# A change to a kernel

A Trainium2 kernel in raw Bass. Each change is traced through the code before it is run; then its result is given, and at the end why.

## The inputs

From the reference program:

~~~python
kernel_name = 'mk_gnn_ffn_d2_gnn_r8_39edf8'
~~~

The reference program's inputs, by name, type and shape:

~~~text
x: float32 [6250, 256]
src: int32 [106250]
dst: int32 [106250]
edge_attr3_1x1: float32 [106250, 1, 1]
L0_gnn_W: float32 [256, 256]
L0_gnn_w_att_src: float32 [1, 4, 64]
L0_gnn_w_att_dst: float32 [1, 4, 64]
L0_ffn_gamma: float32 [256]
L0_ffn_beta: float32 [256]
L0_ffn_Wr: float32 [256, 8]
L0_ffn_br: float32 [8]
L0_ffn_W1: float32 [8, 256, 512]
L0_ffn_b1: float32 [8, 512]
L0_ffn_W2: float32 [8, 512, 256]
L0_ffn_b2: float32 [8, 256]
L1_gnn_W: float32 [256, 256]
L1_gnn_attn_l: float32 [8, 32]
L1_gnn_attn_r: float32 [8, 32]
L1_ffn_Wr: float32 [256, 8]
L1_ffn_br: float32 [8]
L1_ffn_W1: float32 [8, 256, 512]
L1_ffn_b1: float32 [8, 512]
L1_ffn_W2: float32 [8, 512, 256]
L1_ffn_b2: float32 [8, 256]
L1_ffn_gamma: float32 [256]
L1_ffn_beta: float32 [256]
~~~

## The kernel

This version passes the check below. Parts that the changes do not touch are left out, as marked.

~~~python
import concourse.bass as bass
from concourse import mybir
import math
from contextlib import ExitStack, contextmanager
F32 = mybir.dt.float32
BF16 = mybir.dt.bfloat16
F32R = mybir.dt.float32r
I32 = mybir.dt.int32
U32 = mybir.dt.uint32
ALU = mybir.AluOpType
ACT = mybir.ActivationFunctionType
AX = mybir.AxisListType
# ... lines 13 to 16 left out
P = 128
KD = D // P
TILES = 832
CH = 16
CHUNKS = TILES // CH
RING = 4
# ... lines 23 to 50 left out
ROWS_OF_TILE = 256
# ... lines 52 to 64 left out
SCHEDULE = ({
    "dve": {-8: ["one_hot"], -4: ["scan_1"], -2: ["carries"], -1: ["bring", "carry_on"], 0: ["scan_2"],
            1: ["ce_1"], 2: ["scan_3"], 3: ["sum_0", "backward"], 4: ["leaky_0"], 5: ["meet", "ce_2"],
            7: ["scan_4", "ce_3"], 9: ["sum_1"], 10: ["leaky_1"], 11: ["diff", "ce_4"],
            12: ["ce_5", "weights"]},
# ... lines 70 to 72 left out
}, {
    "dve": {-8: ["one_hot"], -4: ["scan_1"], -2: ["carries"], -1: ["bring", "carry_on"],
            1: ["scan_2", "ce_1"], 2: ["scan_3"], 3: ["sum_0"], 4: ["backward", "leaky_0"],
            5: ["meet", "ce_2"], 7: ["scan_4", "ce_3"], 9: ["sum_1", "leaky_1", "diff", "ce_4", "ce_5"],
            11: ["weights"]},
# ... lines 78 to 81 left out
class Kernel:
# ... lines 83 to 90 left out
    def sb(self, name, shape, dt=F32):
        return self.stack.enter_context(self.nc.sbuf_tensor(name, shape, dt))
# ... lines 93 to 107 left out
def emit(nc, a):
    k = Kernel(nc, a)
    with k.root:
        k.ps = k.root.enter_context(nc.psum_tensor("ps", [P, 8, 512], F32))
# ... lines 112 to 183 left out
def begin(k):
    nc, a, H = k.nc, k.a, HEADS[0]
    x = a["x"]
    W = D + 2 * H
    S = lambda name: k.sem(f"begin_{name}")
# ... lines 189 to 194 left out
    with k.phase():
# ... lines 196 to 219 left out
        psT = [k.ps[:, u, 0:KD * P].rearrange("p (h n) -> p h n", h=KD) for u in range(3)]
        psO = [k.ps[:, 3 + u, 0:W] for u in range(3)]
        psW = k.ps[:, 6, 0:512].rearrange("p (h n) -> p h n", h=KD)
        psA = k.ps[:, 7, 0:KD * 2 * H].rearrange("p (h n) -> p h n", h=KD)
        view = lambda ap: ap.rearrange("(g p) e -> p g e", p=G)
        loads = [(dT[:, :, :], view(a["dst_t"])), (prevT[:, :, :], view(a["dst_prev_t"])),
                 (nextT[:, :, :], view(a["dst_next_t"])), (dE[:, :], a["dst_e"]),
                 (n0E[:, :], a["n0"].to_broadcast([P, TILES])), (n0raw[:, :], a["n0"]),
# ... lines 228 to 230 left out
        with nc.Block() as block:
# ... lines 232 to 286 left out
            def _(dve):
# ... lines 288 to 310 left out
                def rows(g):
# ... lines 312 to 314 left out
                    for b, n in blocks(g):
                        nc.vector.tensor_scalar(xb[0:n, u, b, :], xb[0:n, u, b, :], mv[0:n, u, b, 0:1], mv[0:n, u, b, 1:2],
                                                ALU.subtract, ALU.mult).then_inc(S("normed"), 1)
# ... lines 318 to 324 left out
                def prep_2():
                    prep_step(nc.vector.tensor_tensor(pen[:, :, :], dT[:, :, :], prevT[:, :, :], ALU.not_equal), 3)
                    prep_step(nc.vector.tensor_scalar(pen[:, :, :], pen[:, :, :], -BIG, None, ALU.mult), 4)
                def prep_3():
                    prep_step(nc.vector.tensor_tensor(penr[:, :, :], dT[:, :, :], nextT[:, :, :], ALU.not_equal), 5)
                    prep_step(nc.vector.tensor_scalar(penr[:, :, :], penr[:, :, :], -BIG, None, ALU.mult), 6)
                def prep_4():
                    prep_step(nc.vector.tensor_tensor(relT[:, :, :], dT[:, :, :], firstT[:, :, :].to_broadcast([G, GT, P]), ALU.subtract), 7)
# ... lines 333 to 340 left out
                nc.vector.tensor_copy(wT[:, :, :], psW).then_inc(S("wT"), 1)
# ... lines 342 to 345 left out
                nc.vector.tensor_copy(wext[:, :, D:W], psA).then_inc(S("wext"), 1)
# ... lines 347 to 356 left out
            def _(pe):
                pe.wait_ge(S("w"), 48)
                for m in range(KD):
                    for h in range(KD):
                        last = nc.tensor.transpose(psW[:, m, h * P:(h + 1) * P], wsb[:, h, m * P:(m + 1) * P], k.ident[:, :])
                last.then_inc(S("wTp"), 1)
                pe.wait_ge(S("wT"), 1)
                for h in range(KD):
                    for m in range(KD):
                        last = nc.tensor.matmul(psA[:, h, :], wT[:, m, h * P:(h + 1) * P], attsb[:, m, :],
# ... lines 367 to 470 left out
def norm_rows(k, dve, tag, x, stats, mv, out, n, each=None, between=None):
    dve.wait_ge(k.sem(tag + "_rstd"), n)
    for b in range(x.shape[1]):
        last = k.nc.vector.tensor_scalar(out[:, b, :], x[:, b, :], mv[:, b, 0:1], mv[:, b, 1:2], ALU.subtract, ALU.mult)
# ... lines 475 to 487 left out
def table1(k):
    nc, a, H = k.nc, k.a, HEADS[1]
    W = D + 2 * H
    S = lambda name: k.sem(f"tab_{name}")
# ... lines 492 to 513 left out
    psT = [k.ps[:, u, 0:KD * P].rearrange("p (h n) -> p h n", h=KD) for u in range(3)]
    psO = [k.ps[:, 3 + u, 0:W] for u in range(3)]
    psW = k.ps[:, 6, 0:512].rearrange("p (h n) -> p h n", h=KD)
    psA = k.ps[:, 7, 0:KD * 2 * H].rearrange("p (h n) -> p h n", h=KD)
# ... lines 518 to 570 left out
    def vector(dve):
        nc.vector.memset(zpad[:, :], 0.0).then_inc(S("zpad"), 1)
        def sums(g):
# ... lines 574 to 576 left out
            for j in range(2):
                for b, n in enumerate(sizes[g]):
                    last = nc.vector.scalar_tensor_tensor(xb[0:n, u, b, :], ya[0:n, j, u, b, :], k.share[0:n, first_block[g] + b, j:j + 1],
                                                          xb[0:n, u, b, :], ALU.mult, ALU.add)
# ... lines 581 to 593 left out
        def rows(g):
# ... lines 595 to 601 left out
            for b in range(count):
                nc.vector.tensor_scalar(xn[0:n, g % TRING, b, :], xb[0:n, u, b, :], mv[0:n, u, b, 0:1], mv[0:n, u, b, 1:2],
                                        ALU.subtract, ALU.mult).then_inc(S("normed"), 1)
        dve.wait_ge(S("wTp"), 1)
        nc.vector.tensor_copy(wT[:, :, :], psW).then_inc(S("wT"), 1)
# ... lines 607 to 611 left out
        nc.vector.tensor_copy(wext[:, :, D:W], psA).then_inc(S("wext"), 1)
# ... lines 613 to 620 left out
    def tensor(pe):
        pe.wait_ge(S("w"), 32)
        pe.wait_ge(k.sem("ex_evicted"), NT)
        for m in range(KD):
            for h in range(KD):
                last = nc.tensor.transpose(psW[:, m, h * P:(h + 1) * P], wsb[:, h, m * P:(m + 1) * P], k.ident[:, :])
        last.then_inc(S("wTp"), 1)
        pe.wait_ge(S("wT"), 1)
        for h in range(KD):
            for m in range(KD):
                last = nc.tensor.matmul(psA[:, h, :], wT[:, m, h * P:(h + 1) * P], attsb[:, m, :],
# ... lines 632 to 667 left out
                pool.wait_ge(S(f"stored{u}"), 32 * (g // TRING))
            pool.sem_inc(S("pause"), 1)
            nc.gpsimd.tensor_copy(parts[0:n, u, 0:count, 0, :], value).then_inc(S("part0"), 1)
            pool.wait_ge(S("part0"), g + 1)
            nc.gpsimd.tensor_tensor(rest[0:n, u, 0:count, 0, :], value, parts[0:n, u, 0:count, 0, :], ALU.subtract).then_inc(S("rest0"), 1)
            pool.wait_ge(S("rest0"), g + 1)
            nc.gpsimd.tensor_copy(parts[0:n, u, 0:count, 1, :], rest[0:n, u, 0:count, 0, :]).then_inc(S("part1"), 1)
            pool.wait_ge(S("part1"), g + 1)
            nc.gpsimd.tensor_tensor(rest[0:n, u, 0:count, 1, :], rest[0:n, u, 0:count, 0, :], parts[0:n, u, 0:count, 1, :], ALU.subtract).then_inc(S("rest1"), 1)
            pool.wait_ge(S("rest1"), g + 1)
            nc.gpsimd.tensor_copy(parts[0:n, u, 0:count, 2, :], rest[0:n, u, 0:count, 1, :]).then_inc(S("parts"), 1)
        pool.wait_ge(S("pad"), 16)
    def scalar(act):
        def root(g):
            u, n, count = g % XRING, sizes[g][0], len(sizes[g])
            act.wait_ge(S("var"), g + 1)
            nc.scalar.activation(mv[0:n, u, 0:count, 1:2], mv[0:n, u, 0:count, 1:2], ACT.Sqrt, bias=k.eps[0:n, :]).then_inc(S("root"), 1)
        def turned(m):
            g, b = block_of[m]
            n = sizes[g][b]
            act.wait_ge(S("turned"), m + 1)
            if m >= 3:
                act.wait_ge(S("product"), m - 2)
            nc.scalar.copy(xt[:, m % 3, :, 0:n], psT[m % 3][:, :, 0:n]).then_inc(S("xt"), 1)
        def product(m):
            g, b = block_of[m]
            n, u = sizes[g][b], g % TRING
            act.wait_ge(S("product"), m + 1)
            if b == 0 and g >= TRING:
                act.wait_ge(S(f"stored{u}"), 32 * (g // TRING))
            nc.scalar.copy(tb[0:n, u, b, :], psO[m % 3][0:n, :]).then_inc(S("row"), 1)
        def clear(m):
            cols = slice(m * CLEAR, min(PADN, (m + 1) * CLEAR))
            if cols.start < PADN:
                nc.scalar.copy(k.acc[0:H, KD, cols], k.zero[0:H, :].to_broadcast([H, cols.stop - cols.start])).then_inc(S("cleared"), 1)
        root(0)
        root(1)
        for m, (g, b) in enumerate(block_of):
            if b == 0 and g + 2 < NGRP:
                root(g + 2)
            turned(m)
            clear(m)
            if m:
                product(m - 1)
        product(len(block_of) - 1)
    return sync, tensor, scalar, gpsimd, vector, early, first_x
def edges(k, layer):
    nc, a, H = k.nc, k.a, HEADS[layer]
    t = f"e{layer}"
    R = H * CH
    DH = D // H
    W = D + H
    S = lambda name: k.sem(f"edge{layer}_{name}")
    with k.phase():
        g = k.sb(t + "g", [P, RING, CH, W])
        relc = k.sb(t + "relc", [P, RING, CH])
        relrow = k.sb(t + "relrow", [P, RING, CH * P], BF16)
        pen = k.sb(t + "pen", [R, RING, P])
        penr = k.sb(t + "penr", [R, RING, P])
        edw = k.sb(t + "edw", [P, RING, CH, 3 * H], BF16)
        pt = k.sb(t + "pt", [P, CH * P], BF16)
        esrc = k.sb(t + "esrc", [P, R])
        ad = k.sb(t + "ad", [P, R])
        zz = k.sb(t + "zz", [P, 2, R])
        ll = k.sb(t + "ll", [P, 2, R])
        dd = k.sb(t + "dd", [P, R])
        wt = k.sb(t + "wt", [P, RING, R])
        wd = k.sb(t + "wd", [P, RING, R]) if layer == 0 else None
        scan1 = k.sb(t + "scan1", [R, P])
        scan2 = k.sb(t + "scan2", [R, P])
        scan3 = k.sb(t + "scan3", [R, P])
        scan4 = k.sb(t + "scan4", [R, P])
        FLAT = H * (CH + 1)
        cpen = k.sb(t + "cpen", [1, FLAT + 1])
        carry = k.sb(t + "carry", [1, FLAT])
        back = k.sb(t + "back", [1, FLAT])
        brought = k.sb(t + "brought", [1, R])
        later = k.sb(t + "later", [1, R])
        ce = k.sb(t + "ce", [1, 2, H])
        frow = k.sb(t + "frow", [1, 3 * P])
        onehot = k.sb(t + "onehot", [P, NSLOT, P])
        msg = k.sb(t + "msg", [P, NSLOT, D])
# ... lines 750 to 755 stand in the diff
        aggr = [ps[:, q, 0:3 * P].rearrange("p (s n) -> p s n", s=3) for q in range(NSLOT)]
        with nc.Block() as block:
            @block.gpsimd
            def _(pool):
                for c in range(CHUNKS):
                    u = c % RING
                    if c >= RING:
                        pool.wait_ge(S("chunk_done"), c - RING + 1)
                        pool.sem_inc(S("slot_taken"), 1)
                    for j in range(CH):
                        row = k.srcE[:, c * CH + j:c * CH + j + 1].bitcast(U32)
                        nc.gpsimd.indirect_dma_start(
                            g[:, u, j, :], None, k.rows, bass.IndirectOffsetOnAxis(ap=row, axis=0),
                        ).then_inc(S(f"gathered{u}"), 16)
            def gathered(eng, c, i, u):
                eng.wait_ge(S(f"gathered{u}"), i * (16 * CH) + 16 * CH)
            @block.sync
            def _(sp):
                def load(c, i, u, used=True):
                    _, at0 = nc.values_load_multi_w_load_instructions(
                        k.n0[0:1, bass.ds(c * CH, CH)], engines=[ENGINE.SP], min_val=0, max_val=N - 1,
                        skip_runtime_bounds_check_because="destinations are nodes, clamped at zero on the chip")
                    rows = c * CH
                    if used:
                        sp.wait_ge(S("weights"), c - (RING - 1))
                        sp.sem_inc(S("loads_free"), 1)
                    sem = S(f"loaded{u}")
                    sp.dma_start(relrow[:, u, :].rearrange("p (o n) -> p o n", o=1),
                                 k.reld[bass.ds(rows, CH), :].rearrange("(o t) e -> o (t e)", o=1).rearrange("(z o) n -> z o n", z=1).to_broadcast([P, 1, CH * P])).then_inc(sem, 16)
                    for h in range(H):
                        sp.dma_start(pen[h * CH:(h + 1) * CH, u, :], k.seg[bass.ds(rows, CH), :]).then_inc(sem, 16)
                        sp.dma_start(penr[h * CH:(h + 1) * CH, u, :], k.segr[bass.ds(rows, CH), :]).then_inc(sem, 16)
                    for j in range(CH):
                        sp.dma_start(edw[:, u, j, :], k.edst[bass.ds(at0[j], P), :]).then_inc(sem, 16)
                for c in range(CHUNKS):
                    load(c, c // RING, c % RING, used=c >= RING)
            LOADS = 16 * (1 + 2 * H + CH)
            def loaded(eng, i, u):
                eng.wait_ge(S(f"loaded{u}"), i * LOADS + LOADS)
            def act_scores(act, c, i, u):
                n = c + 1
                def first():
                    gathered(act, c, i, u)
                    act.wait_ge(S("zz0"), n)
                    nc.scalar.copy(hj(esrc[:, :]), g[:, u, :, D:W].rearrange("p j h -> p h j")).then_inc(S("esrc"), 1)
                def small():
                    nc.scalar.copy(relc[:, u, :], k.relE[:, bass.ds(c * CH, CH)]).then_inc(S("relc"), 1)
                    nc.scalar.copy(flat(cpen[:, 0:FLAT])[:, :, 1:CH + 1],
                                   k.single_row[0:1, bass.ds(c * CH, CH)].rearrange("o (z j) -> o z j", z=1).to_broadcast([1, H, CH])).then_inc(S("cpen"), 1)
                def expand():
                    act.wait_ge(S("expanded"), n * 4 + 4)
                    act.wait_ge(S("ce"), n * CE - (CE - 1))
                    nc.scalar.copy(hj(ad[:, :]), psA.rearrange("p (j h) -> p h j", h=H)).then_inc(S("ad"), 1)
                def exps():
                    act.wait_ge(S("diff"), n + 1)
                    nc.scalar.activation(wt[:, u, :], dd[:, :], ACT.Exp).then_inc(S("exp"), 1)
                def factor():
                    act.wait_ge(S("ce"), n * CE + 1)
                    ours = ce[:, 1, :].rearrange("o (h z) -> o h z", z=1).to_broadcast([1, H, DH])
                    nc.scalar.activation(frow[:, 0:D].rearrange("o (h d) -> o h d", h=H), ours, ACT.Exp)
                    nc.scalar.activation(frow[:, D:D + H], ce[:, 1, :], ACT.Exp).then_inc(S("frow"), 1)
                return {"first": first, "small": small, "expand": expand, "exps": exps, "factor": factor}
            def pe_scores(pe, c, i, u):
                n = c + 1
                def hold(name, value=None):
                    pe.wait_ge(S(name), n if value is None else value)
                    pe.sem_inc(S("pause"), 1)
                def turn():
                    hold("esrc")
                    nc.tensor.transpose(psX, esrc[:, :], k.ident[:, :]).then_inc(S("esrc_t"), 1)
                def last_row():
                    hold("scan1")
                    nc.tensor.transpose(flat(psFwd)[:, :, 1:CH + 1], scan1[:, P - 1:P], k.ident[0:R, 0:R]).then_inc(S("last_ps"), 1)
                def column():
                    hold("brought")
                    nc.tensor.matmul(psCol, brought[:, :], k.ones[0:1, :], start=True, stop=True).then_inc(S("col"), 1)
                def expand(x):
                    pe.wait_ge(S("pt"), n)
                    for j in range(x * CH // 4, (x + 1) * CH // 4):
                        for part in range(3):
                            last = nc.tensor.matmul(psA[:, j * H:(j + 1) * H], pt[:, j * P:(j + 1) * P], edw[:, u, j, part * H:(part + 1) * H],
                                                    start=(part == 0), stop=(part == 2))
                    last.then_inc(S("expanded"), 1)
                def first_row():
                    hold("scan3")
                    nc.tensor.transpose(flat(psBack)[:, :, 0:CH], scan3[:, 0:1], k.ident[0:R, 0:R]).then_inc(S("first_ps"), 1)
                def column2():
                    hold("later")
                    nc.tensor.matmul(psCol2, later[:, :], k.ones[0:1, :], start=True, stop=True).then_inc(S("col2"), 1)
                def running():
                    hold("scan4")
                    nc.tensor.transpose(psR, scan4[:, :], k.ident[0:R, 0:R]).then_inc(S("max_ps"), 1)
                def factor():
                    pe.wait_ge(S("frow"), n + 1)
                    for s in range(3):
                        last = nc.tensor.matmul(psF[:, s:s + 1], frow[:, s * P:(s + 1) * P], k.ones[0:1, :], start=True, stop=True)
                    last.then_inc(S("fac_ps"), 1)
                return {"turn": turn, "last_row": last_row, "column": column, "expand0": lambda: expand(0), "expand1": lambda: expand(1),
                        "expand2": lambda: expand(2), "expand3": lambda: expand(3), "first_row": first_row,
                        "column2": column2, "running": running, "factor": factor}
            CE = 5
            def dve_scores(dve, c, i, u):
                n = c + 1
                scan = nc.vector.tensor_tensor_scan
                def one_hot():
                    loaded(dve, i, u)
                    dve.wait_ge(S("expanded"), n * 4)
                    dve.sem_inc(S("pause"), 1)
                    nc.vector.tensor_scalar(pt[:, :], relrow[:, u, :], k.part[:, :], None, ALU.is_equal).then_inc(S("pt"), 1)
                def scan_1():
                    loaded(dve, i, u)
                    dve.wait_ge(S("esrc_t"), n)
                    scan(scan1[:, :], pen[:, u, :], psX, -BIG, ALU.add, ALU.max).then_inc(S("scan1"), 1)
                def carries():
                    dve.wait_ge(S("last_ps"), n)
                    dve.wait_ge(S("cpen"), n)
                    dve.wait_ge(S("carried"), n)
                    scan(carry[:, :], cpen[:, 0:FLAT], psFwd, -BIG, ALU.add, ALU.max).then_inc(S("carry"), 1)
                def bring():
                    dve.wait_ge(S("carry"), n)
                    nc.vector.tensor_copy(hj(brought[:, :]), flat(carry[:, :])[:, :, 0:CH]).then_inc(S("brought"), 1)
                def carry_on():
                    nc.vector.tensor_copy(flat(psFwd)[:, :, 0:1], flat(carry[:, :])[:, :, CH:CH + 1]).then_inc(S("carried"), 1)
                def scan_2():
                    dve.wait_ge(S("col"), n)
                    scan(scan2[:, :], pen[:, u, :], psX, psCol, ALU.add, ALU.max).then_inc(S("scan2"), 1)
                def scan_3():
                    dve.wait_ge(S("scan2"), n)
                    scan(scan3[:, ::-1], penr[:, u, ::-1], scan2[:, ::-1], -BIG, ALU.add, ALU.max).then_inc(S("scan3"), 1)
                def backward():
                    dve.wait_ge(S("first_ps"), n)
                    scan(back[:, ::-1], cpen[:, FLAT:0:-1], psBack[:, ::-1], -BIG, ALU.add, ALU.max).then_inc(S("back"), 1)
                def meet():
                    dve.wait_ge(S("back"), n)
                    nc.vector.tensor_copy(hj(later[:, :]), flat(back[:, :])[:, :, 1:CH + 1]).then_inc(S("later"), 1)
                def scan_4():
                    dve.wait_ge(S("col2"), n)
                    scan(scan4[:, ::-1], penr[:, u, ::-1], scan2[:, ::-1], psCol2, ALU.add, ALU.max).then_inc(S("scan4"), 1)
                def sum_0():
                    dve.wait_ge(S("ad"), n)
                    nc.vector.tensor_tensor(zz[:, 0, :], esrc[:, :], ad[:, :], ALU.add).then_inc(S("zz0"), 1)
                def leaky_0():
                    dve.wait_ge(S("zz0"), n + 1)
                    nc.vector.scalar_tensor_tensor(ll[:, 0, :], zz[:, 0, :], SLOPE, zz[:, 0, :], ALU.mult, ALU.max).then_inc(S("ll0"), 1)
                def sum_1():
                    dve.wait_ge(S("max_ps"), n)
                    nc.vector.tensor_tensor(zz[:, 1, :], psR, ad[:, :], ALU.add).then_inc(S("zz1"), 1)
                def leaky_1():
                    dve.wait_ge(S("zz1"), n)
                    nc.vector.scalar_tensor_tensor(ll[:, 1, :], zz[:, 1, :], SLOPE, zz[:, 1, :], ALU.mult, ALU.max).then_inc(S("ll1"), 1)
                def diff():
                    dve.wait_ge(S("ll0"), n)
                    dve.wait_ge(S("ll1"), n)
                    dve.wait_ge(S("exp"), n)
                    nc.vector.tensor_tensor(dd[:, :], ll[:, 0, :], ll[:, 1, :], ALU.subtract).then_inc(S("diff"), 1)
                def weights():
                    dve.wait_ge(S("exp"), n + 1)
# ... lines 913 to 920 stand in the diff
                    dve.wait_ge(S("brought"), n)
                    dve.wait_ge(S("frow"), n)
                    first = k.first_row[0:1, bass.ds(c * CH, 1)].to_broadcast([1, H])
                    ce_step(1, nc.vector.tensor_tensor(ce[:, 0, :], hj(brought[:, :])[:, :, 0], first, ALU.add))
                def ce_2():
                    dve.wait_ge(S("ce"), n * CE - (CE - 2))
                    ce_step(2, nc.vector.tensor_tensor(ce[:, 1, :], ce[:, 0, :], hj(ad[0:1, :])[:, :, 0], ALU.add))
                def ce_3():
                    dve.wait_ge(S("ce"), n * CE - (CE - 3))
                    ce_step(3, nc.vector.scalar_tensor_tensor(ce[:, 0, :], ce[:, 1, :], SLOPE, ce[:, 1, :], ALU.mult, ALU.max))
                def ce_4():
                    dve.wait_ge(S("ce"), n * CE - (CE - 4))
                    ce_step(4, nc.vector.tensor_tensor(ce[:, 0, :], ce[:, 0, :], hj(ll[0:1, 1, :])[:, :, 0], ALU.subtract))
                def ce_5():
                    dve.wait_ge(S("ce"), n * CE - (CE - 5))
                    ce_step(5, nc.vector.tensor_scalar(ce[:, 1, :], ce[:, 0, :], -200.0, None, ALU.max))
                return dict(one_hot=one_hot, scan_1=scan_1, carries=carries, bring=bring, carry_on=carry_on, scan_2=scan_2, scan_3=scan_3,
                            backward=backward, meet=meet, scan_4=scan_4, sum_0=sum_0, leaky_0=leaky_0, sum_1=sum_1,
                            leaky_1=leaky_1, diff=diff, weights=weights, ce_1=ce_1, ce_2=ce_2, ce_3=ce_3, ce_4=ce_4, ce_5=ce_5)
            BY_ACT = ACT_TILES[layer]
            BY_DVE = [j for j in range(CH) if j not in BY_ACT]
            def weight(u, j):
                return hj((wd if layer == 0 else wt)[:, u, :])[:, :, j:j + 1]
            def onehot_of(dve, c, u, j):
                dve.wait_ge(S("summed"), c * CH + (j + 1))
# ... lines 946 to 959 stand in the diff
                n = c * CH + (j + 1)
                window = k.acc[:, :, bass.ds(at0[j], P)]
                if j == 0:
                    dve.wait_ge(S("fac_ps"), c + 1)
                    dve.wait_ge(S("added"), n + (NSLOT - 1))
                    first = k.acc[:, :, bass.ds(at0[0], 1)]
                    nc.vector.tensor_tensor(first, first, psF.rearrange("p (s o) -> p s o", o=1), ALU.mult).then_inc(S("rescaled"), 1)
                    dve.wait_ge(S("rescaled"), c + 1)
                dve.wait_ge(S("summed"), n + NSLOT)
                dve.wait_ge(S("added"), n + (NSLOT - 1))
                nc.vector.tensor_tensor(window, window, aggr[j % NSLOT], ALU.add).then_inc(S("added"), 1)
                if j + AHEAD < CH:
                    operands(dve, c, i, u, j + AHEAD)
                elif after:
                    operands(dve, *after, j + AHEAD - CH)
            def act_tile(act, c, i, u, j):
                if j == BY_ACT[0]:
                    act.wait_ge(S("weights"), c + 1)
                    gathered(act, c, i, u)
                act.wait_ge(S("summed"), c * CH + (j + 1))
                for h in range(H):
                    last = nc.scalar.activation(msg[:, j % NSLOT, h * DH:(h + 1) * DH], g[:, u, j, h * DH:(h + 1) * DH], ACT.Copy,
                                                scale=weight(u, j)[:, h, :])
                last.then_inc(S("msg_act"), 1)
            def pe_tile(pe, c, i, u, j):
                n = c * CH + (j + 1)
                q = j % NSLOT
                pe.wait_ge(S("added"), n)
                pe.wait_ge(S("onehot"), n)
                mine = BY_ACT if j in BY_ACT else BY_DVE
                pe.wait_ge(S("msg_act" if j in BY_ACT else "msg_dve"), c * len(mine) + (mine.index(j) + 1))
                for s in range(KD):
                    nc.tensor.matmul(aggr[q][:, s, :], msg[:, q, s * P:(s + 1) * P], onehot[:, q, :], start=True, stop=True)
                nc.tensor.matmul(aggr[q][0:H, KD, :], hj(wt[:, u, :])[:, :, j], onehot[:, q, :], start=True, stop=True).then_inc(S("summed"), 1)
            SCORE_AT = SCHEDULE[layer]
            def scores_after(engine, scores, following, second, j):
                table = SCORE_AT[engine]
                if following and j in table:
                    for name in table[j]:
                        scores(*following)[name]()
                if second and j - CH in table:
                    for name in table[j - CH]:
                        scores(*second)[name]()
            def scores_before(engine, scores):
                for j in range(-CH, CH):
                    scores_after(engine, scores, (0, 0, 0), None, j)
                for j in range(CH):
                    scores_after(engine, scores, None, (1, 0, 1), j)
            def all_turns(eng, turn):
                def place(c):
                    return (c, c // RING, c % RING) if c < CHUNKS else None
                for c in range(CHUNKS):
                    turn(place(c), place(c + 1), place(c + 2))
            @block.vector
            def _(dve):
                for q in range(NSLOT):
                    nc.vector.memset(ps[:, q, :], 0.0).then_inc(S("added"), 1)
                nc.vector.memset(cpen[:, :], -BIG).then_inc(S("carry_init"), 1)
                nc.vector.memset(psFwd, -BIG).then_inc(S("carry_init"), 1)
                nc.vector.memset(psBack, -BIG).then_inc(S("carry_init"), 1)
                nc.vector.memset(frow[:, :], 1.0).then_inc(S("carry_init"), 1)
                dve.wait_ge(S("carry_init"), 4)
                for name in ("diff", "zz0", "carried", "ce"):
                    dve.sem_inc(S(name), 1)
                scores_before("dve", lambda *x: dve_scores(dve, *x))
                for j in range(AHEAD):
                    operands(dve, 0, 0, 0, j)
                def turn(this, following, second):
                    c, i, u = this
                    _, at0 = nc.values_load_multi_w_load_instructions(
                        k.n0[0:1, bass.ds(c * CH, CH)], engines=[ENGINE.DVE], min_val=0, max_val=N - 1,
                        skip_runtime_bounds_check_because="destinations are nodes, clamped at zero on the chip")
                    for j in range(CH):
                        dve_tile(dve, c, i, u, j, at0, following)
                        scores_after("dve", lambda *x: dve_scores(dve, *x), following, second, j)
                    dve.wait_ge(S("added"), c * CH + (CH + NSLOT))
                    dve.sem_inc(S("chunk_done"), 1)
                all_turns(dve, turn)
            @block.tensor
            def _(pe):
# ... lines 1040 to 1060 left out
def dispatch(k):
    nc, a, H = k.nc, k.a, HEADS[0]
    DH = D // H
    S = lambda name: k.sem(f"n0_{name}")
# ... lines 1065 to 1089 left out
    before = k.sb("n0before", [P, P], BF16)
# ... lines 1091 to 1102 left out
    ps = k.ps
    psX = [ps[:, q, 0:D + H] for q in range(4)]
    psY = [ps[:, 4 + q, 0:KD * P].rearrange("p (h n) -> p h n", h=KD) for q in range(2)]
    psL = [ps[:, 6 + q, 0:GROUP * E].rearrange("p (b e) -> p b e", e=E) for q in range(2)]
    psC = [ps[:, 6 + q, 128:128 + (GROUP + 1) * E].rearrange("p (b e) -> p b e", e=E) for q in range(2)]
    consts = [(gamma[:, :], a["L0_ffn_gamma"].rearrange("o (h p) -> p (o h)", p=P)),
              (beta[:, :], a["L0_ffn_beta"].rearrange("o (h p) -> p (o h)", p=P)),
              (wr[:, :, :], a["L0_ffn_Wr"].rearrange("(h p) e -> p h e", p=P)),
              (br[:, 0, :], a["L0_ffn_br"].to_broadcast([P, E]))]
# ... lines 1112 to 1151 left out
    def tensor(pe):
        def turn_in(g, b):
# ... lines 1154 to 1157 left out
            for h in range(KD):
                nc.tensor.transpose(psX[m % 4][0:n, h * P:(h + 1) * P], k.acc[:, h, row:row + n], k.ident[:, :])
            nc.tensor.transpose(psX[m % 4][0:n, D:D + H], k.acc[0:H, KD, row:row + n], k.ident[0:H, 0:H]).then_inc(S("turned_in"), 1)
# ... lines 1161 to 1178 left out
        def count(g):
# ... lines 1180 to 1182 left out
            for b in range(nb):
                later = src[:, b:b + 1, :].to_broadcast([P, nb - b, E])
# ... lines 1185 to 1250 left out
    def vector(dve):
        def invert_den(g, b):
            m, n = first_block[g] + b, sizes[g][b]
            dve.wait_ge(S("turned_in"), m + 1)
            nc.vector.reciprocal(rd[0:n, m % 4, :], psX[m % 4][0:n, D:D + H]).then_inc(S("rden"), 1)
        def divide(g, b):
# ... lines 1257 to 1261 left out
            for h in range(H):
                mine = xb[0:n, u, b, h * DH:(h + 1) * DH]
                last = nc.vector.scalar_tensor_tensor(mine, psX[m % 4][0:n, h * DH:(h + 1) * DH], rd[0:n, m % 4, h:h + 1], mine, ALU.mult, ALU.add)
# ... lines 1265 to 1276 left out
        def normalise(g, b):
# ... lines 1278 to 1285 left out
            nc.vector.tensor_scalar(y[0:n, uy, b, 0, 0:D], xb[0:n, u, b, :], mv[0:n, u, b, 0:1], mv[0:n, u, b, 1:2],
                                    ALU.subtract, ALU.mult).then_inc(S("y"), 1)
        def route_steps(g):
            n, nb, u = sizes[g][0], len(sizes[g]), g % 2
            each = k.iota[0:n, 0:E].rearrange("p (z e) -> p z e", z=1).to_broadcast([n, nb, E])
            mine = logits[0:n, u, 0:nb, :]
            share_of = slice(first_block[g], first_block[g] + nb)
            def bias():
                dve.wait_ge(S("logit"), g + 1)
                nc.vector.tensor_tensor(mine, mine, br[0:n, :, :].to_broadcast([n, nb, E]), ALU.add).then_inc(S("biased"), 1)
# ... lines 1296 to 1311 left out
            def hits():
                dve.wait_ge(S("idxf"), g + 1)
                dve.sem_inc(S("pause"), 1)
                for j in range(2):
                    last = nc.vector.tensor_tensor(hit[0:n, j, 0:nb, :], each, idxf[0:n, 0:nb, j:j + 1].to_broadcast([n, nb, E]), ALU.is_equal)
# ... lines 1317 to 1320 left out
            def slots():
                dve.wait_ge(S("counted"), g + 1)
                dve.wait_ge(S("run"), g + 1)
                nc.vector.tensor_tensor(slot[0:n, 0:nb, :], psC[u][0:n, 0:nb, :], k.run[0:n, :, :].to_broadcast([n, nb, E]), ALU.add).then_inc(S("slot"), 1)
            def pick():
                dve.wait_ge(S("slot"), g + 1)
                dve.sem_inc(S("pause"), 1)
                for j in range(2):
                    last = nc.vector.tensor_tensor(picked[0:n, j, 0:nb, :], hit[0:n, j, 0:nb, :], slot[0:n, 0:nb, :], ALU.mult)
# ... lines 1330 to 1351 left out
        nc.vector.tensor_scalar(dest[:, :, 1], k.iota[:, 0:NB], float(P), k.part[:, :], ALU.mult, ALU.add).then_inc(S("dest_made"), 1)
# ... lines 1353 to 1358 left out
        nc.vector.tensor_scalar(k.run[:, 0, :], k.iota[:, 0:E], float(REGION), None, ALU.mult).then_inc(S("run"), 1)
# ... lines 1360 to 1377 left out
def nodes1(k):
    nc, H = k.nc, HEADS[1]
    DH = D // H
    S = lambda name: k.sem(f"n1_{name}")
# ... lines 1382 to 1395 left out
    with k.phase():
# ... lines 1397 to 1403 left out
        ps = k.ps
        psX = [ps[:, q, 0:D + H] for q in range(4)]
        psY = [ps[:, 4 + q, 0:KD * P].rearrange("p (h n) -> p h n", h=KD) for q in range(3)]
# ... lines 1407 to 1413 left out
        with nc.Block() as block:
# ... lines 1415 to 1433 left out
            def _(pe):
                def turn_in(m):
# ... lines 1436 to 1438 left out
                    for h in range(KD):
                        nc.tensor.transpose(psX[m % 4][0:n, h * P:(h + 1) * P], k.acc[:, h, m * P:m * P + n], k.ident[:, :])
                    nc.tensor.transpose(psX[m % 4][0:n, D:D + H], k.acc[0:H, KD, m * P:m * P + n], k.ident[0:H, 0:H]).then_inc(S("turned_in"), 1)
# ... lines 1442 to 1504 left out
            def _(dve):
                def invert_den(m):
                    n = size(m)
                    dve.wait_ge(S("turned_in"), m + 1)
                    nc.vector.reciprocal(rd[0:n, m % 4, :], psX[m % 4][0:n, D:D + H]).then_inc(S("rden"), 1)
                def divide(m):
# ... lines 1511 to 1514 left out
                    share = rd[0:n, m % 4, :].rearrange("p (h z) -> p h z", z=1).to_broadcast([n, H, DH])
                    nc.vector.tensor_tensor(heads(msg[0:n, m % MSG, :]), heads(psX[m % 4][0:n, 0:D]), share, ALU.mult).then_inc(S("msg"), 1)
# ... lines 1517 to 1531 left out
                def normalise(g):
# ... lines 1533 to 1541 left out
                    for b in range(nb):
                        nc.vector.tensor_scalar(y[0:n, g % 2, b, :], xb[0:n, u, b, :], mv[0:n, u, b, 0:1], mv[0:n, u, b, 1:2],
                                                ALU.subtract, ALU.mult).then_inc(S("y"), 1)
# ... lines 1545 to 1601 left out
def route(k):
    nc, a = k.nc, k.a
    S = lambda name: k.sem(f"rt_{name}")
# ... lines 1605 to 1636 left out
    def vector(dve):
# ... lines 1638 to 1646 left out
        nc.vector.tensor_scalar(start[:, :], k.iota[0:1, 0:MOST], float(ROWS_OF_TILE), None, ALU.mult)
        link(nc.vector.tensor_scalar(region[:, :], k.iota[0:1, 0:E], float(REGION), None, ALU.mult))
        link(nc.vector.tensor_tensor(count[:, :, 0], k.run[0:1, 0, :], region[:, :], ALU.subtract))
        link(nc.vector.tensor_tensor(begun[:, :, :], start[:, :].rearrange("p (z j) -> p z j", z=1).to_broadcast([1, E, MOST]),
                                     count[:, :, :].to_broadcast([1, E, MOST]), ALU.is_lt))
        link(nc.vector.tensor_reduce(tiles[:, :], begun[:, :, :], AX.X, ALU.add))
        link(nc.vector.tensor_tensor_scan(tiles_upto[:, :], ones8[:, :], tiles[:, :], 0.0, ALU.mult, ALU.add))
        link(nc.vector.tensor_tensor(tiles_before[:, 0, :], tiles_upto[:, :], tiles[:, :], ALU.subtract))
        link(nc.vector.tensor_scalar(last_tile[:, 0, :], tiles[:, :], -1.0, 0.0, ALU.add, ALU.max))
        link(nc.vector.tensor_tensor(past[:, :, :], tiles_upto[0:1, 0:E - 1].rearrange("o (z e) -> o z e", z=1).to_broadcast([1, NT, E - 1]),
                                     k.iota[0:1, 0:NT].rearrange("o (t z) -> o t z", z=1).to_broadcast([1, NT, E - 1]), ALU.is_le))
        link(nc.vector.tensor_reduce(expertf[:, :, 0], past[:, :, :], AX.X, ALU.add))
        link(nc.vector.tensor_copy(k.expert[:, :], expertf[:, :, 0]))
        each = k.iota[0:1, 0:E].rearrange("o (z e) -> o z e", z=1).to_broadcast([1, NT, E])
        link(nc.vector.tensor_tensor(own[:, :, :], each, expertf[:, :, :].to_broadcast([1, NT, E]), ALU.is_equal))
        for value, into in ((tiles_before, local), (last_tile, limit)):
            link(nc.vector.tensor_tensor(part[:, :, :], own[:, :, :], value[0:1, :, :].to_broadcast([1, NT, E]), ALU.mult))
# ... lines 1664 to 1666 left out
        link(nc.vector.tensor_scalar(local[:, :, 0], local[:, :, 0], float(ROWS_OF_TILE), None, ALU.mult))
        link(nc.vector.scalar_tensor_tensor(local[:, :, 0], expertf[:, :, 0], float(REGION), local[:, :, 0], ALU.mult, ALU.add))
# ... lines 1669 to 1673 left out
        link(nc.vector.tensor_tensor(k.share[:, :, 1:2], k.share[:, :, 0:1], e2[:, :, :], ALU.mult))
    return sync, scalar, vector, landed
def experts(k):
    nc, a = k.nc, k.a
    S = lambda name: k.sem(f"ex_{name}")
# ... lines 1679 to 1692 left out
    ps = k.ps
    psX = [ps[:, q, 0:KD * ROWS_OF_TILE].rearrange("p (h n) -> p h n", h=KD) for q in range(2)]
    psH = [[ps[:, 2 + 2 * q + c // 2, (c % 2) * ROWS_OF_TILE:(c % 2 + 1) * ROWS_OF_TILE] for c in range(KH)] for q in range(2)]
    psY = [ps[:, 6 + q, 0:SUB * D].rearrange("p (s d) -> p s d", s=SUB) for q in range(2)]
# ... lines 1697 to 1707 left out
    def sync(sp, first, last):
        for t in range(first, last):
# ... lines 1710 to 1715 left out
            if t == 1:
                sp.wait_ge(k.sem("n0_turned_in"), NB)
                for e in range(E):
                    sp.dma_start(b2[:, e, :], a["L0_ffn_b2"][e:e + 1, :].to_broadcast([P, D])).then_inc(S("b2"), 16)
# ... lines 1720 to 1751 left out
    def tensor(pe):
        def turn(t):
# ... lines 1754 to 1756 left out
            for s in range(SUB):
                for h in range(KD):
                    last = nc.tensor.transpose(psX[q][:, h, s * P:(s + 1) * P], xs[:, q, s, h * P:(h + 1) * P], k.ident[:, :])
# ... lines 1760 to 1794 left out
    def scalar(act):
# ... lines 1796 to 1808 left out
        def clear(t):
            cols = slice(t * PIECE, min(PADN, (t + 1) * PIECE))
            nc.scalar.copy(k.acc[:, 0:KD, cols], k.zero[:, :].rearrange("p (h n) -> p h n", h=1).to_broadcast([P, KD, cols.stop - cols.start])).then_inc(S("cleared"), 1)
# ... lines 1812 to 1826 left out
    def vector(dve):
        dve.wait_ge(S("norm"), 32)
        def scale(t):
# ... lines 1830 to 1838 left out
            for h in range(KD):
                last = nc.vector.tensor_scalar(xT[:, q, h, :], psX[q][:, h, :], gamma[:, h:h + 1], beta[:, h:h + 1], ALU.mult, ALU.add)
# ... lines 1841 to 1847 left out
        def evict(t, e):
# ... lines 1849 to 1853 left out
            nc.vector.tensor_tensor(out[:, q, :, :], psY[q], b2[:, bass.ds(e, 1), :].to_broadcast([P, SUB, D]), ALU.add).then_inc(S("evicted"), 1)
# ... lines 1855 to 1864 left out
def ffn1(k):
    nc, a = k.nc, k.a
    S = lambda name: k.sem(f"f1_{name}")
# ... lines 1868 to 1897 left out
    ps = k.ps
    psH = [[ps[:, 2 * q + c // 2, (c % 2) * 256:(c % 2) * 256 + GTOK] for c in range(KH)] for q in range(2)]
    psY = [ps[0:TB, 4 + q, 0:2 * D].rearrange("p (t d) -> p t d", t=2) for q in range(2)]
    with nc.Block() as block:
        @block.sync
        def _(sp):
            for dst, src in [(gamma[:, 0, :], a["L1_ffn_gamma"].to_broadcast([TB, D])), (beta[:, 0, :], a["L1_ffn_beta"].to_broadcast([TB, D])),
# ... lines 1905 to 1916 left out
        def _(pe):
            for h in range(KD):
                last = nc.tensor.matmul(ps[:, 0, h:h + 1], k.ysum[:, h * P:(h + 1) * P], k.ones[:, :], start=True, stop=True)
# ... lines 1920 to 1922 left out
            for h in range(KD):
                last = nc.tensor.matmul(ps[0:1, 1, 0:E], mean[:, h:h + 1], wr[:, h, :], start=(h == 0), stop=(h == KD - 1))
            last.then_inc(S("logit_ps"), 1)
            pe.wait_ge(S("pair"), 1)
            nc.tensor.matmul(ps[:, 2, 0:K], ones[:, :], pair[:, 0:K], start=True, stop=True).then_inc(S("pcol_ps"), 1)
            pe.wait_ge(S("b2m"), 1)
            for j in range(K):
                last = nc.tensor.matmul(ps[0:TB, 3, 0:D], ones[:, 0:TB], b2m[:, j, :], start=(j == 0), stop=(j == K - 1))
# ... lines 1931 to 1939 left out
        def _(act):
            act.wait_ge(S("mean_ps"), 1)
            nc.scalar.mul(mean[:, :], ps[:, 0, 0:KD], 1.0 / N).then_inc(S("mean"), 1)
# ... lines 1943 to 1948 left out
        def _(dve):
# ... lines 1950 to 1956 left out
            link(nc.vector.tensor_tensor(row[:, 0, :], ps[0:1, 1, 0:E], br[:, :], ALU.add))
            def softmax(n):
# ... lines 1959 to 1963 left out
                link(nc.vector.tensor_scalar(row[:, 3, :], row[:, 2, :], row[:, 4, 2:3], None, ALU.mult))
            softmax(1)
            link(nc.vector.tensor_scalar(row[:, 5, :], row[:, 3, :], float(N), CAPACITY, ALU.mult, ALU.max))
            link(nc.vector.reciprocal(row[:, 5, :], row[:, 5, :]))
            link(nc.vector.tensor_scalar(row[:, 5, :], row[:, 5, :], CAPACITY, None, ALU.mult))
            link(nc.vector.tensor_tensor(row[:, 0, :], row[:, 3, :], row[:, 5, :], ALU.mult))
# ... lines 1970 to 1976 left out
            nc.vector.tensor_tensor(pair[:, 1:2], pair[:, 0:1], pair[:, 3:4], ALU.mult).then_inc(S("pair"), 1)
            dve.wait_ge(S("pcol_ps"), 1)
            link(nc.vector.tensor_copy(pcol[:, :], ps[:, 2, 0:K]))
            dve.wait_ge(S("w"), 16 * 4 * K)
            for j in range(K):
                link(nc.vector.tensor_scalar(w2s[:, j, :, :], w2[:, j, :, :], pcol[:, j:j + 1], None, ALU.mult))
            link(nc.vector.tensor_scalar(b2m[:, 0, :], b2[:, 0, :], pcol[0:1, 0:1], None, ALU.mult))
            nc.vector.tensor_scalar(b2m[:, 1, :], b2[:, 1, :], pcol[0:1, 1:2], None, ALU.mult).then_inc(S("b2m"), 1)
            dve.wait_ge(S("bias_ps"), 1)
            nc.vector.tensor_copy(bias[:, 0, :], ps[0:TB, 3, 0:D])
# ... lines 1987 to 1989 left out
    with nc.Block() as block:
# ... lines 1991 to 2061 left out
        def _(dve):
# ... lines 2063 to 2065 left out
            both = lambda row: row[:, :, :].to_broadcast([TB, 2, D])
            def finish(g, i, q):
# ... lines 2068 to 2077 left out
                nc.vector.tensor_tensor(z[:, q, :, :], z[:, q, :, :], both(gamma), ALU.mult).then_inc(S("scaled"), 1)
# ... lines 2079 to 2112 left out
def laid_out(inputs):
# ... lines 2114 to 2131 left out
    for layer, (left, right) in enumerate([("L0_gnn_w_att_src", "L0_gnn_w_att_dst"), ("L1_gnn_attn_l", "L1_gnn_attn_r")]):
        H = HEADS[layer]
        DH = D // H
        att = np.zeros((D, 2 * H), np.float32)
        for side, name in enumerate((left, right)):
            v = np.asarray(inputs[name]).reshape(H, DH)
            for h in range(H):
                att[h * DH:(h + 1) * DH, side * H + h] = v[h]
        out[f"att{layer}"] = att
        f = np.arange(D)
        spread = np.zeros((H, KD, P), np.float32)
        spread[f // DH, f // P, f % P] = 1
        out[f"spread{layer}"] = spread
# ... lines 2145 to 2159 left out
~~~

## The check

Each version is built for the chip and then run in the instruction-level simulator with its race detector on. The run must end, and the outputs must be finite and agree with the reference within bounds. A version can fail by a data race, a semaphore race, a deadlock, NaN or inf, wrong values, a read of memory that it has not written, or a refusal by the build. The simulator fills memory that was never written with NaN and refuses most reads of bytes that still belong to an earlier tile. The race detector takes semaphore waits and drains, with what follows from them, as order. Queue order serves between TensorE's matmuls and transposes, except in the row-tile case below; on another engine it does not order a compute instruction's write after an earlier compute instruction's read, whatever the distance. It also counts as data races, when nothing orders them, two engines on one PSUM bank and 32-partition quadrant, reads included; two matmuls from different row tiles of one tiling mode into one bank and quadrant; and two Pool instructions in which different Q7 cores both read or both write the same 16 partitions, the cores being counted from each operand's start partition. A wait on an engine's compute instruction covers its earlier compute instructions. Most reads of SBUF or PSUM bytes last written under another tensor's name are refused, padding included.

## Change 1, to the kernel above

~~~diff
--- before.py
+++ after.py
@@ -750,6 +750,7 @@
         ps = k.ps
         psX, psR, psA, psF = ps[0:R, 4, 0:P], ps[:, 5, 0:R], ps[:, 6, 0:R], ps[:, 7, 0:3]
         psCol, psCol2 = ps[0:R, 4, 256:257], ps[0:R, 4, 258:259]
+        psW = [ps[:, 7, (1 + q) * P:(1 + q) * P + R] for q in range(2)]
         psFwd, psBack = ps[0:1, 5, P:P + FLAT], ps[0:1, 5, 320:320 + FLAT]
         flat = lambda ap: ap.rearrange("o (h j) -> o h j", h=H)
         hj = lambda ap: ap.rearrange("p (h j) -> p h j", h=H)
@@ -913,8 +914,10 @@
                     if layer == 0:
                         dist = k.distE[:, bass.ds(c * CH, CH)].rearrange("p (z j) -> p z j", z=1).to_broadcast([P, H, CH])
                         nc.vector.tensor_tensor(hj(wd[:, u, :]), hj(wt[:, u, :]), dist, ALU.mult).then_inc(S("weights"), 1)
+                        dve.wait_ge(S("weights"), n + 1)
                     else:
                         dve.sem_inc(S("weights"), 1)
+                    nc.vector.tensor_copy(psW[c % 2], (wd if layer == 0 else wt)[:, u, :]).then_inc(S("weights_ps"), 1)
                 def ce_step(m, ins):
                     ins.then_inc(S("ce"), 1)
                 def ce_1():
@@ -946,14 +949,14 @@
                 nc.vector.tensor_scalar(onehot[:, j % NSLOT, :], k.iota_b[:, :], relc[:, u, j:j + 1], None, ALU.is_equal).then_inc(S("onehot"), 1)
             def message_of(dve, c, u, j):
                 nc.vector.tensor_tensor(msg[:, j % NSLOT, :].rearrange("p (h d) -> p h d", h=H), g[:, u, j, 0:D].rearrange("p (h d) -> p h d", h=H),
-                                        weight(u, j).to_broadcast([P, H, DH]), ALU.mult).then_inc(S("msg_dve"), 1)
+                                        hj(psW[c % 2])[:, :, j:j + 1].to_broadcast([P, H, DH]), ALU.mult).then_inc(S("msg_dve"), 1)
             def operands(dve, c, i, u, j):
                 if j == 0:
                     dve.wait_ge(S("relc"), c + 1)
                 onehot_of(dve, c, u, j)
                 if j in BY_DVE:
                     if j == BY_DVE[0]:
-                        dve.wait_ge(S("weights"), c + 1)
+                        dve.wait_ge(S("weights_ps"), c + 1)
                         gathered(dve, c, i, u)
                     message_of(dve, c, u, j)
             def dve_tile(dve, c, i, u, j, at0, after):
~~~

### Trace

1. Inventory, in the diff's order.
   - Hunk 1 adds `psW`, two `[P, R]` fp32 views in bank 7, starting at columns 128 and 256.
   - Hunk 2, in `weights()`, adds `dve.wait_ge(S("weights"), n + 1)` in layer 0. In both layers it adds a DVE copy of `wd` or `wt` slot `u` to `psW[c % 2]`, incrementing the new semaphore `weights_ps`.
   - Hunk 3 makes `message_of` take the weight from `psW[c % 2]`.
   - Hunk 3 also makes the first DVE message wait `weights_ps >= c + 1` in place of `weights >= c + 1`.

2. Does `psW` fit? `pen` has R partitions, so R is at most 128. The views end by columns 256 and 384, within the 512 fp32 columns of a bank. `psF` holds columns 0 to 2 of bank 7, so no bytes overlap.

3. Are the operands legal? The Trainium skill lets VectorE write 4-byte data to PSUM and allows one tensor input from PSUM per VectorE instruction. The copy is fp32. `message_of` has `g` in SBUF and `psW` in PSUM, which is one PSUM input. Legality closes.

4. Who writes the message operand first? `tensor_copy(psW[c % 2], ...)` covers all P partitions and R columns under the tensor `ps`, and the wait on `weights_ps` stands before the first message of the chunk. A `start=True` matmul into `psF` clears bits and not data, so the `psW` values survive it. Initialisation closes.

5. Does the new wait in layer 0 have the right number? `dve_scores` sets `n = c + 1`. For chunk 0, n is 1. The multiply does `.then_inc(S("weights"), 1)`, taking the count from 0 to 1 if nothing was preloaded. The new line then waits for `n + 1`, which is 2.

6. Is `weights` preloaded, as some others are? `exp` at `n + 1` sits in the same function, and `diff` waits `exp >= n`, which is 1 at chunk 0 before any chunk's exponential. So `exp` must be preloaded in lines left out. For `weights`, the DVE preamble list is `("diff", "zz0", "carried", "ce")`, which omits it. The ACT and PE preambles are not printed, so the old waits have to decide.

7. The old consumers give the base value. `act_tile` waits `weights >= c + 1` before reading `weight(u, j)`, which is `wd` in layer 0. With a preload of 1, chunk 0's ACT read could precede the DVE multiply, with no other printed wait on that write. `load` waits `weights >= c - (RING - 1)`. For c = 4 that is 1, meaning chunk 0 has finished with slot 0. With a preload it would be vacuous and the DMA would overwrite `pen` and `penr` in use. Both counts fit a base of 0 and contradict a base of 1.

8. Can anyone else supply the second increment? The printed increments of `weights` are the layer 0 multiply and the layer 1 `sem_inc`, both in the DVE's own `weights()`. The names carry `edge{layer}_`, so the layers do not share it. Chunk 1's multiply stands later on the same DVE stream, behind the blocked wait.

9. Walk chunk 0. `scores_before("dve", ...)` first calls `weights` at table position 12. DVE passes `exp >= 2`, multiplies, count 1, then waits for 2. Chunk 1's `weights` is placed in the later main turns. The same gap would appear at a middle chunk: c = 20 brings the count to 21 and waits for 22. The last chunk, 51, would bring 52 and wait for 53. DVE stops at chunk 0. ACT then holds at `weights >= 1` satisfied, but PE waits for `onehot` and `msg_dve`, which DVE never issues. Nothing breaks the stop.

10. Would bank 7 also be at fault? PE's `factor()` writes `psF` after `frow`, which depends on `ce_5`. The new copy comes after `ce_5` on DVE and waits only for `exp` and, in layer 0, `weights`. Neither side waits for the other in the prologue: `fac_ps` is first awaited in `dve_tile` at `j == 0`, and `factor` does not wait for `weights_ps`. The Trainium skill calls any two engines on one bank and quadrant a collision, whatever the columns. That is a real second fault. In layer 0, though, the copy sits behind the wait that never passes, so it is never executed there, and layer 1 comes later.

11. Is the reuse of `psW[c % 2]` by chunk c + 2 safe? The messages of chunk c lead to `msg_dve`, then `summed`, which DVE awaits in `dve_tile`. That chain orders the overwrite, so this place closes.

12. Weighing: the off-by-one wait in layer 0 is met first and holds on every schedule, since the only increments are on the waiting queue itself. The bank 7 conflict between the copy and `factor()` ranks second, because the hang shields it. The forecast is a hang in layer 0, at chunk 0's `weights()`.

Verdict before the run: it deadlocks (chance of passing: 2 in 100).

### Result

The version deadlocked.

~~~text
DeadlockException: Deadlock detected!
simulate(): machine quiescent with 41 timeline(s) still parked — deadlock:
  core 0 I-10509: parked on SemWait { wait: SyncWait { sync_type: semaphore, id: 110, ant_name: Some("edge0_weights"), wait_mode: sem_ge_imm, wait_value: Some(2), wait_reg: None }, receive_overhead_ns: 7 }
  core 0 I-1603: parked on SemWait { wait: SyncWait { sync_type: semaphore, id: 104, ant_name: Some("edge0_chunk_done"), wait_mode: sem_ge_imm, wait_value: Some(1), wait_reg: None }, receive_overhead_ns: 8 }
  core 0 I-23019: parked on SemWait { wait: SyncWait { sync_type: semaphore, id: 120, ant_name: Some("edge0_pt"), wait_mode: sem_ge_imm, wait_value: Some(2), wait_reg: None }, receive_overhead_ns: 29 }
~~~

## Trying a fix

Steps 5 to 9 found this: `edge0_weights` parked at `wait_value` 2 is `n + 1` for chunk 0, where the multiply reaches 1. The wait must be `n`. Step 10's bank 7 conflict would show next, so `psF` must leave that bank.

~~~diff
--- before.py
+++ after.py
@@ -749,5 +749,5 @@
         msg = k.sb(t + "msg", [P, NSLOT, D])
         ps = k.ps
-        psX, psR, psA, psF = ps[0:R, 4, 0:P], ps[:, 5, 0:R], ps[:, 6, 0:R], ps[:, 7, 0:3]
+        psX, psR, psA, psF = ps[0:R, 4, 0:P], ps[:, 5, 0:R], ps[:, 6, 0:R], ps[:, 0, 3 * P:3 * P + 3]
         psCol, psCol2 = ps[0:R, 4, 256:257], ps[0:R, 4, 258:259]
         psW = [ps[:, 7, (1 + q) * P:(1 + q) * P + R] for q in range(2)]
@@ -854,5 +854,5 @@
                 return {"turn": turn, "last_row": last_row, "column": column, "expand0": lambda: expand(0), "expand1": lambda: expand(1),
                         "expand2": lambda: expand(2), "expand3": lambda: expand(3), "first_row": first_row,
-                        "column2": column2, "running": running, "factor": factor}
+                        "column2": column2, "running": running, "factor": lambda: None, "write_factor": factor}
             CE = 5
             def dve_scores(dve, c, i, u):
@@ -915,5 +915,5 @@
                         dist = k.distE[:, bass.ds(c * CH, CH)].rearrange("p (z j) -> p z j", z=1).to_broadcast([P, H, CH])
                         nc.vector.tensor_tensor(hj(wd[:, u, :]), hj(wt[:, u, :]), dist, ALU.mult).then_inc(S("weights"), 1)
-                        dve.wait_ge(S("weights"), n + 1)
+                        dve.wait_ge(S("weights"), n)
                     else:
                         dve.sem_inc(S("weights"), 1)
@@ -995,4 +995,6 @@
                     nc.tensor.matmul(aggr[q][:, s, :], msg[:, q, s * P:(s + 1) * P], onehot[:, q, :], start=True, stop=True)
                 nc.tensor.matmul(aggr[q][0:H, KD, :], hj(wt[:, u, :])[:, :, j], onehot[:, q, :], start=True, stop=True).then_inc(S("summed"), 1)
+                if j == 0:
+                    pe_scores(pe, c, i, u)["write_factor"]()
             SCORE_AT = SCHEDULE[layer]
             def scores_after(engine, scores, following, second, j):
~~~

The wait now equals the count. Bank 7 belongs to DVE alone. `psF` takes bank 0's free columns 384 to 386, written after tile 0's matmuls: the rescale waits for `fac_ps`, and PE returns to bank 0 only after tile 0's `added`. `frow` is overwritten only after a later `ce_5`, behind that rescale. The remaining risk is an unprinted PE line that uses `psF` or relies on the old place of `factor`; it is likely small. Chance of passing: 84 in 100.

The patched version passed the check.

The run confirms the count `n` and the moved `psF` only together, without testing the bank 7 conflict alone; a chip did not run it. The patch cures the hang and keeps the message operand in PSUM. It gives up writing the factor to `psF` before tile 0: the rescale now follows that tile's matmuls. "`psF` must leave that bank" is too strong, since waits on both sides could order bank 7.

## Why change 1 failed

The rule comes from the code: `weights` starts at 0 and gains one per chunk, unlike the preloaded `exp`, `diff` and `zz0`. Before the change, the first DVE message's wait for `c + 1` ordered its read. The Trainium skill's VectorE page says that the drain after each VectorE instruction does not make such a same-engine read after write safe, so in layer 0 the copy needs a wait too, with a count that can be reached. A chip would hang as well, since nothing else there would raise the count. That was not run.

The trace in hindsight. The forecast was right. Steps 5 to 9 decided it: the target, the base argued from the old waits in step 7, and increments that stand only on the blocked queue.

Step 9 is false where it says "PE waits for `onehot` and `msg_dve`", and the printed messages do not show where ACT stands. The printed wait on `edge0_pt` for 2 is the one in PE's `expand` for chunk 1's scores, in the prologue and before any message tile.

Step 6 rested on left-out preambles; step 7 and the result settle them for `weights`. The failing run never reached step 10's bank 7 conflict, so its result does not test it. The patched version lacks it: `psF` moves to bank 0, written after tile 0's matmuls, and `psW` alone keeps bank 7 among the printed lines of this phase.

To carry over. When a wait is added right behind an engine's own increment, compute the count from that semaphore's starting value, not from the `n + 1` used for preloaded neighbours, and check whether the missing increment lies behind the wait on the same queue.
